# A change to a kernel

A Trainium2 kernel in raw Bass. Each change is traced through the code before it is run; then its result is given, and at the end why.

## The inputs

From the reference program:

~~~python
kernel_name = 'mk_audio_tower_d2_tok_aud1d768_r4_823f70'
~~~

The reference program's inputs, by name, type and shape:

~~~text
x: float32 [16, 40000]
L0_tok_mel_filters: float32 [40, 51]
L0_tok_dct: float32 [13, 40]
L0_tok_w_proj: float32 [13, 192]
L0_tok_b_proj: float32 [192]
L0_attn_w_qkv: float32 [192, 576]
L0_attn_w_proj: float32 [192, 192]
L0_attn_b_proj: float32 [192]
L0_ffn_Wr: float32 [192, 8]
L0_ffn_br: float32 [8]
L0_ffn_Wgu: float32 [8, 192, 384]
L0_ffn_bgu: float32 [8, 384]
L0_ffn_Wd: float32 [8, 192, 192]
L0_ffn_bd: float32 [8, 192]
L1_attn_w_qkv: float32 [576, 192]
L1_attn_b_qkv: float32 [576]
L1_attn_w_proj: float32 [192, 192]
L1_attn_b_proj: float32 [192]
L1_attn_projection: float32 [64, 16]
L1_ffn_router_w: float32 [16, 192]
L1_ffn_w1: float32 [192, 3072]
L1_ffn_w2: float32 [3072, 192]
~~~

## The kernel

This version passes the check below. Parts that the changes do not touch are left out, as marked.

~~~python
# ... lines 1 to 4 stand in the diff
F32 = mybir.dt.float32
ALU = mybir.AluOpType
ACT = mybir.ActivationFunctionType
AX = mybir.AxisListType
B = 16
P = 125
N = 2 * P
G = 2 * B
C = 192
HEADS = 12
DH = C // HEADS
VW = DH + 1
FRAME = 100
BINS = FRAME // 2 + 1
MELS = 40
MFCC = 13
TOPK = 100
E0 = 8
T0 = E0 * C // 128
E1 = 16
T1 = 24
M = 64
EPS_LN = 1e-5
EPS_LOG = 1e-6
# ... lines 29 to 34 stand in the diff
ROUNDS = (TOPK + 7) // 8
WINDOW = 16
AIM = TOPK - WINDOW // 2 - 0.5
GUESS = 0.2833 / 2.7
FULL = 1024.0
SHIFT = (WINDOW - 0.5) / 2
EDGE = (WINDOW / 2) ** 2 - ((WINDOW - 1) / 2) ** 2
SLOPE = 1.0 / (2.7 * 193.2)
FAR = 4096.0
UH = 4
UT = 2 * UH
UNITS = 3 * B
UB = 6
class Chain:
    def __init__(self, eng, sem):
        self.eng, self.sem, self.k = eng, sem, 0
    def start(self):
        self.eng.sem_clear(self.sem)
        self.k = 0
    def mark(self, ins):
        self.k += 1
        ins.then_inc(self.sem, 1)
    def settle(self):
        if self.k:
            self.wait()
    def wait(self, but=0):
# ... lines 61 to 64 left out
def ge(eng, sem, value):
    if isinstance(value, int) and value <= 0:
        return
    eng.wait_ge(sem, value)
# ... lines 69 to 88 left out
UP_AT = 47
DOWN_AT = UP_AT + 3
END_AT = UP_AT + 15
CN_AT = END_AT + 3
CX_AT = CN_AT + 1
CQ_AT = CX_AT + 1
CF_AT = CQ_AT + 2
CC_AT = CF_AT + 6
CO_AT = CC_AT + 1
CT_AT = CO_AT + 1
CP_AT = CT_AT + 1
CEND_AT = CP_AT + 1
SLOTS = 12 * (B - 1) + CEND_AT + 1
GUS, DNS = 3, 4
RING = 4
def slots():
    for T in range(SLOTS):
        yield T, T // 12, T // 4 % 3, T % 4, T // 12 % 2
def at_slot(T, offset):
    b, rest = divmod(T - offset, 12)
    return b if rest == 0 and 0 <= b < B else None
def m0_at(T, offset):
    b, t = divmod(T - offset, 12)
    return (b, t) if 0 <= b < B else None
def has(b):
    return not isinstance(b, int) or 0 <= b < B
def build(nc, d, out):
    with ExitStack() as ctx:
        def sb(name, shape):
            return ctx.enter_context(nc.sbuf_tensor(name, shape, F32))
        def sem(name):
            return ctx.enter_context(nc.semaphore(name))
# ... lines 121 to 127 stand in the diff
        late = sb("late", [128, 2 * 128 * T1 + T1 * C])
        at = [0]
        def phase():
            at[0] = 0
        def own(shape, area=arena):
            n = int(np.prod(shape[1:]))
            at[0] += n
            assert at[0] <= area.shape[1], (at[0], area.shape)
            v = area[0:shape[0], at[0] - n:at[0]]
            names = "abcde"[:len(shape) - 1]
            if len(names) == 1:
                return v
            sizes = {k: x for k, x in zip(names, shape[1:])}
            return v.rearrange(f"p ({' '.join(names)}) -> p {' '.join(names)}", **sizes)
        ones_col = sb("ones_col", [128, 1])
        c_log = sb("c_log", [128, 1])
        c_ln = sb("c_ln", [128, 1])
        phase()
        w["d_1"] = own([128, 2, 128 * T1], late)
        w["d_2"] = own([128, T1, C], late)
        phase()
        frames = own([FRAME, B * N])
        sq = own([2 * BINS, 2, CH])
        lge = own([MELS + 1, 2, CH])
# ... lines 152 to 189 left out
        gate = own([128, 2, N], late)
        tanh = own([128, 2, N], late)
        up = own([128, 2, N], late)
        gc = own([128, 2, N], late)
        ring = own([128, RING, N], late)
        side = ctx.enter_context(nc.sbuf_tensor("side", [P, 2, 3 * UT], mybir.dt.int32))
        lost = ctx.enter_context(nc.sbuf_tensor("lost", [1, 1], mybir.dt.int32))
        badi = ctx.enter_context(nc.sbuf_tensor("badi", [1, 1], mybir.dt.int32))
        mk = pair[0:P, :].bitcast(mybir.dt.bfloat16).rearrange("p (m t n) -> p m t n", m=2, t=UT)
        vaug = sb("vaug", [P, 2, 2, HEADS, VW])
        rsum = sb("rsum", [P, 2, HEADS, 1])
        o_sb = sb("o_sb", [P, 2, 256])
        oT = sb("oT", [128, 2, N])
        lg = sb("lg", [P, 2, 16])
        rep = sb("rep", [P, 2, 16])
        r8 = sb("r8", [P, 2, 8])
        t8 = sb("t8", [P, 2, 8])
        dl = sb("dl", [P, 2, 16])
        el = sb("el", [P, 2, 16])
        em = sb("em", [P, 2, 16])
        den = sb("den", [P, 2, 1])
        rden = sb("rden", [P, 2, 1])
        comb = sb("comb", [P, 2, 16])
        combT = sb("combT", [16, 2, N])
        phase()
        extra = sb("extra", [128, 8 * N + 512])
        act = own([128, 2, N], extra)
# ... lines 217 to 222 stand in the diff
        cbcs = own([128, 2, E1, N])
        hid, gl = (pair[:, 4 * N * i:4 * N * (i + 1)].rearrange("p (a i n) -> p a i n", a=2, i=2)
                   for i in (0, 1))
        phase()
        osb = own([P, 2, 2, C], extra)
        bd2 = sb("bd2", [E0, C])
        bup1 = sb("bup1", [128, T0])
        qT = sb("qT", [128, 2, 2, N])
        bhalf = sb("bhalf", [128, 8])
        qp = sb("qp", [128, 2 * 3, N])
        kp = sb("kp", [P, 2, HEADS * M])
        xTc = sb("xTc", [128, 2, N])
        vc = sb("vc", [P, 2, HEADS, VW])
        wgu = sb("wgu", [128, GUS, 2, 2, 128])
        wdn = sb("wdn", [128, DNS, C])
        cbd = sb("cbd", [128, HEADS // 2, 2 * VW])
        loaded = {n: sem("ld_" + n) for n in ("tok", "a", "b", "c", "d")}
        consts_set, under_set = sem("consts_set"), sem("under_set")
        bd2_set, bhalf_set, bup1_set = sem("bd2_set"), sem("bhalf_set"), sem("bup1_set")
        dft_ps, sq_set = sem("dft_ps"), sem("sq_set")
        mel_ps, log_set = sem("mel_ps"), sem("log_set")
        w_tok_ps, w_tok_set = sem("w_tok_ps"), sem("w_tok_set")
        tok_ps, tok_set = sem("tok_ps"), sem("tok_set")
        stat_step = sem("stat_step")
# ... lines 247 to 250 left out
        xt_ps = [sem(f"xt_ps{i}") for i in range(4)]
        xt_set = [sem(f"xt_set{i}") for i in range(4)]
        qk_ps, qk_set = sem("qk_ps"), sem("qk_set")
        v_ps, v_set = sem("v_ps"), sem("v_set")
        s_ps, s_set = sem("s_ps"), sem("s_set")
        top_step = sem("top_step")
        start_set, step_set = sem("start_set"), sem("step_set")
        signs_set = [sem(f"signs_set{i}") for i in range(4)]
        bad_set, bad_ps, bad_read = sem("bad_set"), sem("bad_ps"), sem("bad_read")
        full_step = sem("full_step")
        e_set, p_set = sem("e_set"), sem("p_set")
        pt_ps, pt_set, pv_ps = sem("pt_ps"), sem("pt_set"), sem("pv_ps")
        rsum_set = [sem("rsum_setA"), sem("rsum_setC")]
        o_set = [sem("o_setA"), sem("o_setC")]
        ot_ps = [sem("ot_psA"), sem("ot_psC")]
        ot_set = [sem("ot_setA"), sem("ot_setC")]
        proj_ps = [sem("proj_psA"), sem("proj_psC")]
        h_set = {k: sem("h_set_" + k) for k in "ABCD"}
        lg_ps = [sem("lg_ps0"), sem("lg_ps1")]
        rt_step = sem("rt_step")
        lg_read = sem("lg_read")
        dl_set = [sem("dl_set0"), sem("dl_set1")]
        el_set = [sem("el_set0"), sem("el_set1")]
        comb_set = [sem("comb_set0"), sem("comb_set1")]
        ct_ps = [sem("ct_ps0"), sem("ct_ps1")]
# ... lines 276 to 281 stand in the diff
        up_ps = [sem("up_ps0"), sem("up_ps1")]
        gate_set, u_set, tanh_set = sem("gate_set"), sem("u_set"), sem("tanh_set")
        gc_set, act_set = sem("gc_set"), sem("act_set")
        gelu_set = sem("gelu_set")
        hid_set = [sem("hid_set0"), sem("hid_set1")]
        down_ps = [sem("down_ps0"), sem("down_ps1")]
        stored = [sem("stored_even"), sem("stored_odd")]
        cq_ps, cq_set = sem("cq_ps"), sem("cq_set")
        cv_ps, cv_set = sem("cv_ps"), sem("cv_set")
        f_ps, f_set = sem("f_ps"), sem("f_set")
        ctx_ps, ctx_set = sem("ctx_ps"), sem("ctx_set")
        co_ps = sem("co_ps")
        block = ctx.enter_context(nc.Block())
# ... lines 295 to 301 stand in the diff
        n_loads = {k: 16 * len(v) for k, v in LOADS.items()}
        n_loads["tok"] += 32
        n_loads["c"] += 48
        MO = {0: dict(ph=1, E=E0, load="b"), 1: dict(ph=3, E=E1, load="d")}
        def ring_value(b, s):
            return 64 * b + (16, 32, 64)[s // RING]
        @block.sync
        def _(sp):
            def load_up(n):
# ... lines 311 to 318 stand in the diff
            def spread_rows(b):
                dr = rows[b % 2]
                sp.wait_ge(ct_set[0], b + 1)
                ge(sp, gc_set, 12 * (b - 1))
                sp.dma_start(dr, combT[0:E0, b % 2, :]).then_inc(row_set[0], 16)
                sp.wait_ge(row_set[0], 16 * (b + 1))
                for s in range(T0):
                    n = 12 * b + s
                    ge(sp, gc_set, n + 1 - RING)
                    dst = ring[:, s % RING, :]
                    if s < E0:
                        sp.dma_start(dst, dr[s:s + 1, :].to_broadcast([128, N])).then_inc(ring_set[s % RING], 16)
                    else:
                        for lo in (0, 1):
                            e = 2 * (s - E0) + lo
                            sp.dma_start(dst[64 * lo:64 * lo + 64, :],
                                         dr[e:e + 1, :].to_broadcast([64, N])).then_inc(ring_set[s % RING], 16)
                    if n + 2 < 12 * B:
# ... lines 337 to 345 stand in the diff
                    for b in range(B):
                        spread_rows(b)
                    sp.wait_ge(h_set["B"], B)
                if k == "tok":
                    sp.dma_start(mel_tok[MELS:MELS + 1, :], d["btok"]).then_inc(loaded["tok"], 16)
                for name in LOADS[k]:
                    sp.dma_start(w[name][:], d[name]).then_inc(loaded[k], 16)
                if k == "c":
                    bias, of = w["c_bqk"], d["c_bqk"]
                    sp.dma_start(bias[:, 0:4], of).then_inc(loaded[k], 16)
                    sp.dma_start(bias[64:128, 4:8], of[0:64, :]).then_inc(loaded[k], 16)
                    sp.dma_start(bias[0:64, 4:8], of[64:128, :]).then_inc(loaded[k], 16)
        @block.gpsimd
        def _(pool):
            pool.memset(lge, 1.0)
            pool.memset(ones_col[:], 1.0)
            pool.memset(c_log[:], EPS_LOG)
            pool.memset(c_ln[:], EPS_LN)
            pool.memset(vaug[:], 1.0)
            pool.memset(vc[:], 1.0)
            pool.memset(cbd[:], 0.0)
            pool.memset(lg[:], -BIG)
            pool.memset(carrier[0:1, 1:4], 0.0)
            pool.memset(t8[:], -BIG).then_inc(consts_set, 1)
            def spread(b, p):
                pool.wait_ge(row_set[1], (b + 1) * 16)
                ge(pool, hid_set[1], (b - 1) * 12)
                pool.tensor_tensor(carrier[0:1, 1:2], carrier[0:1, 2:3], carrier[0:1, 2:3], ALU.add)
# ... lines 374 to 382 left out
        def _(pe):
# ... lines 384 to 407 left out
            for c in range(NCH + 2):
                if c < NCH:
                    ge(pe, sq_set, c - 1)
                    pe.matmul(bank[c % 2][0:2 * BINS, 0:CH], w["dft"][:],
                              frames[:, c * CH:(c + 1) * CH], start=True, stop=True).then_inc(dft_ps, 1)
# ... lines 413 to 430 left out
            pe.wait_ge(under_set, 1)
# ... lines 432 to 455 left out
            def a_flag(n):
# ... lines 457 to 459 left out
                pe.matmul(bank[1][0:1, 2 * N:2 * N + 1], bad[:], ones_col[0:P, :],
# ... lines 461 to 486 left out
                transposes(o_sb[:], dst).then_inc(ot_ps[k], 1)
            def project(k, b, dst, wp):
                pe.wait_ge(ot_set[k], b + 1)
                for half in (0, 1):
                    ins = two_k(dst[0:P, half * C:(half + 1) * C],
                                lambda t: oT[:, t, half * P:half * P + P],
                                lambda t: wp[:, t, :])
                ins.then_inc(proj_ps[k], 1)
            def a_proj(b):
                project(0, b, bank[0], w["a_p"])
            def route(m, b, p):
                E = MO[m]["E"]
                pe.wait_ge(xt_set[MO[m]["ph"]], b + 1)
                if m == 0:
                    token_major(bank[0], b, p, w["b_r"], E, xTb).then_inc(lg_ps[0], 1)
                else:
                    ge(pe, ct_set[1], b)
                    token_major(bank[4], b, p, w["d_r"], E).then_inc(lg_ps[1], 1)
            def comb_transpose(m, b, p):
                pe.wait_ge(comb_set[m], b + 1)
                E = MO[m]["E"]
                for half in (0, 1):
                    ins = pe.transpose(bank[4 * m][0:E, 64 + half * P:64 + half * P + P],
                                       comb[:, half, 0:E], ident[0:P, 0:P])
# ... lines 511 to 518 stand in the diff
                ins.then_inc(up_ps[0], 1)
            def m0_down(b, s):
                D = bank[6]
                if s == 0:
                    ge(pe, h_set["B"], b)
                    pe.wait_ge(ct_set[0], b + 1)
                    for half in (0, 1):
                        pe.matmul(D[0:P, half * C:(half + 1) * C],
                                  combT[0:E0, b % 2, half * P:half * P + P], bd2[:],
                                  start=half == 0, stop=False, skip_group_check=True)
                n = 12 * b + s
                pe.wait_ge(wdn_set[n % DNS], 16 * (n // DNS + 1))
                pe.wait_ge(hid_set[0], n + 1)
                for half in (0, 1):
                    ins = pe.matmul(D[0:P, half * C:(half + 1) * C],
                                    hid0[:, s % 2, half * P:half * P + P], wdn[:, n % DNS, :],
                                    start=False, stop=s == 11, skip_group_check=True)
                ins.then_inc(down_ps[0], 1)
            bd = w["c_bd"]
            def c_qk(b, i):
                if i == 0:
                    pe.wait_ge(xt_set[2], b + 1)
                    ge(pe, h_set["C"], b)
                else:
                    pe.wait_ge(cq_set, 4 * b + 2)
# ... lines 544 to 600 left out
            for T, i, g, s, p in slots():
                new, after, old, last = (unit(i, g, p, k) for k in (0, -1, 5, 6))
# ... lines 603 to 614 left out
                if new:
                    a_scores(new, s)
# ... lines 617 to 626 left out
                step = m0_at(T, DOWN_AT)
                if step:
                    m0_down(*step)
                step = m0_at(T, CQ_AT)
                if step:
                    b, t = step
# ... lines 633 to 665 left out
                step = m0_at(T, UP_AT)
                if step:
                    m0_up(*step)
            def m1_up(b, p, s):
                ge(pe, gelu_set, 12 * b + s - 2)
                for i in (0, 1):
                    at = 128 * (2 * s + i)
                    ins = two_k(bank[1 + s % 3][:, i * N:(i + 1) * N],
                                lambda t: w["d_1"][:, t, at:at + 128], lambda t: xT[:, p, t, :])
                ins.then_inc(up_ps[1], 1)
            def m1_down(b, p, s):
# ... lines 677 to 680 left out
                for i in (0, 1):
                    for half in (0, 1):
                        ins = pe.matmul(D[0:P, half * C:(half + 1) * C],
                                        hid[:, s % 2, i, half * P:half * P + P], w["d_2"][:, 2 * s + i, :],
# ... lines 685 to 712 left out
        def _(sc):
            sc.wait_ge(consts_set, 1)
            for c in range(NCH + 1):
# ... lines 716 to 720 left out
                if c >= 1:
# ... lines 722 to 724 left out
                    sc.activation(lge[0:MELS, k % 2, :], bank[4][0:MELS, 0:CH], ACT.Ln,
                                  bias=c_log[0:MELS, :]).then_inc(log_set, 1)
            def norm_std(ph):
                sc.wait_ge(stat_set[ph], B)
                sc.activation(std[:], mv[ph][:, :, 1:2], ACT.Sqrt, bias=c_ln[0:P, :]).then_inc(std_set[ph], 1)
# ... lines 730 to 765 left out
            def a_count(u, k, part):
# ... lines 767 to 779 left out
                for t in range(4 * part, 4 * part + 4):
                    ins = sc.activation(mk[:, n_par(u), t, :] if k == 3 else junk[:, t, :],
                                        s_sb[:, ub, t, 0:N], ACT.Sign,
                                        bias=thr[:, (n_par(u) + k + 1) % 2, k, t:t + 1],
                                        scale=-1.0, accum_out=signs[:, k, t:t + 1])
# ... lines 785 to 792 left out
            def a_exp(u, s):
                n, ub = u[3:]
                ge(sc, p_set, UH * n + s - 1)
                for half in (0, 1):
                    t = 2 * s + half
                    ins = sc.activation(e_sb[:, s % 2, half, :], s_sb[:, ub, t, 0:N], ACT.Exp,
                                        bias=nmx[:, ub, t:t + 1], scale=float(DH) ** -0.5)
# ... lines 800 to 820 left out
            def b_std(b):
                sc.wait_ge(stat_set[1], b + 1)
                ge(sc, rstd_set[1], b)
                sc.activation(std[:, 2 * b:2 * b + 2, :], mv[1][:, 2 * b:2 * b + 2, 1:2], ACT.Sqrt,
                              bias=c_ln[0:P, :]).then_inc(std_set[1], 1)
            def c_std(b):
                sc.wait_ge(stat_set[2], b + 1)
                sc.activation(std[:, 2 * b:2 * b + 2, :], mv[2][:, 2 * b:2 * b + 2, 1:2], ACT.Sqrt,
                              bias=c_ln[0:P, :]).then_inc(std_set[2], 1)
            def c_x_copy(b):
                sc.wait_ge(xt_ps[2], b + 1)
                ge(sc, cq_ps, 2 * b)
                ge(sc, cv_ps, b)
                sc.copy(xTc[:, 0, :], bank[0][:, 0:N])
                sc.copy(xTc[:, 1, :], bank[0][:, N:2 * N]).then_inc(xt_set[2], 1)
            def c_qk(b, i):
                sc.wait_ge(cq_ps, 2 * b + i + 1)
                ge(sc, f_ps, 6 * b)
                for tile in (0, 1):
                    sc.activation(qT[:, i, tile, :], bank[7][:, tile * N:(tile + 1) * N], ACT.Identity,
                                  bias=bhalf[:, (0, 1, 2, 7)[2 * i + tile]:(1, 2, 3, 8)[2 * i + tile]],
                                  scale=float(DH) ** -0.25).then_inc(cq_set, 1)
            def c_v(b):
                sc.wait_ge(cv_ps, b + 1)
                ge(sc, ctx_ps, b)
                for half in (0, 1):
                    ins = sc.copy(vc[:, half, :, 0:DH],
                                  bank[1][0:P, half * C:(half + 1) * C].rearrange("p (a d) -> p a d", a=HEADS))
# ... lines 849 to 861 stand in the diff
                    o_copy(0, i - 3, bank[0])
                b = at_slot(T, CX_AT + 1)
                if b is not None:
                    c_x_copy(b)
                step = m0_at(T, CQ_AT + 1)
                if step and step[1] < 2:
                    c_qk(*step)
                b = at_slot(T, CQ_AT + 1)
                if b is not None:
                    c_v(b)
                b = at_slot(T, CP_AT)
                if b is not None:
                    o_copy(1, b, bank[7])
                counted, k = (unit(i, g, p, 4 - s), 3 - s) if s else (unit(i, g, p, 4), 3)
                if counted and s:
                    a_count(counted, k, 0)
                was = (old, s - 2) if s >= 2 else (last, s + 2)
                if was[0]:
                    a_pt(*was)
                if new:
                    a_s(new, s)
                if counted:
                    if s == 0:
                        a_count(counted, k, 0)
                    a_count(counted, k, 1)
                if s == 2 and after:
                    a_qk(after)
                if g == 2 and s == 1 and has(i):
                    a_v(i, p)
                b = at_slot(T, X_AT - 1)
                if b is not None:
                    b_std(b)
                b = at_slot(T, END_AT + 1)
                if b is not None:
                    c_std(b)
                b = at_slot(T, X_AT)
                if b is not None:
                    x_copy(1, b, b % 2, [(up_ps[0], 12 * (b - 1))], xTb)
                b = at_slot(T, LG_AT + 1)
                if b is not None:
                    r_exp(0, b)
                if g == 1 and s == 3 and has(i + 1):
                    x_copy(0, i + 1, 1 - p, [(v_ps, i), (qk_ps, 3 * i)])
# ... lines 905 to 913 stand in the diff
                    if first:
                        x_copy(3, 0, 0, [])
                        r_exp(1, 0)
                        ct_copy(1, 0, 0)
                        send_row(0, 0)
                    for s in range(12):
                        sc.wait_ge(up_ps[1], 12 * b + s + 1)
                        ge(sc, hid_set[1], 12 * b + s - 1)
                        sc.activation(gl[:, s % 2, :, :].rearrange("p i n -> p (i n)"),
                                      bank[1 + s % 3][:, 0:2 * N],
                                      ACT.Gelu_apprx_tanh).then_inc(gelu_set, 1)
                        if s == 9 and not first:
                            store(b - 1, 1 - p)
                        if not last:
                            if s == 1:
                                x_copy(3, b + 1, 1 - p, [(up_ps[1], 12 * b)])
                            if s == 3:
                                r_exp(1, b + 1)
                            if s == 6:
                                ct_copy(1, b + 1, 1 - p)
                                send_row(b + 1, 1 - p)
                batches(sc, body)
            moe()
            store(B - 1, 1)
            for p in (0, 1):
                sc.wait_ge(stored[p], 8 * B)
        @block.vector
# ... lines 941 to 946 stand in the diff
            dv.memset(xnb[:, :, C:C + 1], 1.0)
            dv.memset(o_sb[:, :, C:C + 1], 1.0).then_inc(under_set, 1)
            dv.wait_ge(consts_set, 1)
            stats = Chain(dv, stat_step)
            def carry():
                dv.memset(carrier[0:1, 0:1], 0.0)
            def token_statistics(b):
                for half in (0, 1):
                    stats.mark(dv.bn_stats(st6[:, half, :], hb[:, half, :]))
                stats.wait()
                for half in (0, 1):
                    stats.mark(dv.bn_aggr(mvb[:, half, :], st6[:, half, :]))
                stats.wait()
                dv.tensor_copy(mv[0][:, bass.ds(2 * b, 2), :], mvb[:]).then_inc(stat_set[0], 1)
            def norm_rstd(ph):
                dv.wait_ge(std_set[ph], 1)
                dv.reciprocal(rstd[ph][:], std[:]).then_inc(rstd_set[ph], 1)
                dv.wait_ge(rstd_set[ph], 1)
            def normalise(ph, b, p):
                ge(dv, xt_ps[ph], b - 1)
                for half in (0, 1):
                    g = 2 * b + half
                    ins = dv.tensor_scalar(xn[:, p, half, 0:C], h[:, g, :], mv[ph][:, g, 0:1],
                                           rstd[ph][:, g, :], ALU.subtract, ALU.mult)
                ins.then_inc(xn_set[ph], 1)
            def add_experts(b):
                dv.wait_ge(down_ps[0], 12 * b + 12)
                hv = h[:, 2 * b:2 * b + 2, :].rearrange("p g c -> p (g c)")
                dv.tensor_tensor(hv, hv, bank[6][0:P, 0:2 * C], ALU.add).then_inc(h_set["B"], 1)
            def add_to_h(ph, b, acc, ready, value, hs):
                dv.wait_ge(ready, value)
                hv = h[:, 2 * b:2 * b + 2, :].rearrange("p g c -> p (g c)")
                dv.tensor_tensor(hv, hv, acc[0:P, 0:2 * C], ALU.add).then_inc(hs, 1)
# ... lines 980 to 1001 left out
            dv.tensor_scalar(bhalf[:], w["c_bqk"][:], float(DH) ** -0.25, None, ALU.mult).then_inc(bhalf_set, 1)
            dv.tensor_scalar(bup1[:], w["b_bu"][:], 1.0, None, ALU.add).then_inc(bup1_set, 1)
            dv.tensor_scalar(bd2[:], w["b_bd"][:], 2.0, None, ALU.mult).then_inc(bd2_set, 1)
# ... lines 1005 to 1007 left out
            scale = float(DH) ** -0.5
            def a_steps(b, g, p):
# ... lines 1010 to 1030 left out
                top.link(dv.tensor_scalar(miss, count, -1.0, middle, ALU.mult, ALU.add))
# ... lines 1032 to 1040 left out
                top.mark(dv.tensor_tensor(width, width, miss, ALU.mult))
                top.mark(dv.tensor_copy(ends[:, q, :, 1:4, :], ends[:, 1 - q, :, 0:3, :]))
                top.wait(but=1)
                top.link(dv.tensor_tensor(width, width, inverse, ALU.mult))
                dv.tensor_tensor(flat(thr[:, q, 1:4, :]), t, width, ALU.add).then_inc(step_set, 1)
            def a_start_and_rank(u, r):
# ... lines 1047 to 1055 left out
                if r:
# ... lines 1057 to 1062 left out
                    top.mark(dv.tensor_tensor(tied[:, 0:four], mks[:, 0:four], mks[:, four:2 * four], ALU.mult))
                    top.mark(dv.tensor_scalar(rank[:, m, :], signs[:, 3, :], 0.5, TOPK - 1.0 - N / 2,
                                              ALU.mult, ALU.add))
                    top.wait(but=1)
                    top.mark(dv.tensor_tensor(tied[:, four:four + two], tied[:, 0:two], tied[:, two:four], ALU.mult))
                if u:
# ... lines 1069 to 1071 left out
                    top.mark(dv.scalar_tensor_tensor(way, s_sb[:, ub, :, N], -1.0 / N, mx, ALU.mult, ALU.add))
                if r:
                    top.wait(but=3 if u else 0)
                    top.mark(dv.tensor_scalar(tied[:, four + two:2 * four], tied[:, four:four + two], 0.0, None,
                                              ALU.is_equal, ALU.add, accum_out=ties[:]))
                    top.mark(dv.scalar_tensor_tensor(places, rank[:, m, :], WINDOW - 1.0, rank[:, m, :],
                                                     ALU.subtract, ALU.mult))
                    top.wait(but=1)
                    top.mark(dv.tensor_scalar(limit, ties[:], -SHIFT, EDGE, ALU.mult, ALU.add))
                if u:
                    top.wait(but=3 if r else 0)
                    top.mark(dv.scalar_tensor_tensor(first, way, GUESS - 1.0, mx, ALU.mult, ALU.add))
                    top.mark(dv.tensor_scalar(nmx[:, ub, :], mx, -scale, None, ALU.mult))
                if r:
                    top.wait(but=2 if u else 0)
                    top.mark(dv.tensor_scalar(spots[:], places, limit, None, ALU.is_ge, ALU.add, accum_out=outside))
                if u:
                    top.wait(but=2 if r else 1)
                    top.mark(dv.scalar_tensor_tensor(end[:, T_LO, :], way, -FAR * SLOPE, first, ALU.mult, ALU.add))
                if r:
                    top.wait(but=1 if u else 0)
                    ge(dv, bad_ps, nr)
                    dv.scalar_tensor_tensor(bad[:], outside, FULL, ties[:],
                                            ALU.mult, ALU.add).then_inc(bad_set, 1)
                if u:
                    top.wait()
                    dv.scalar_tensor_tensor(end[:, T_HI, :], way, FAR * SLOPE, first,
                                            ALU.mult, ALU.add).then_inc(start_set, 1)
# ... lines 1100 to 1106 left out
            def a_full(u):
                n, ub = u[3:]
                m = n_par(u)
                with dv.If_ne(flag, 0):
                    full.start()
                    for t in range(UT):
                        full.mark(dv.tensor_scalar(mk[:, m, t, :], s_sb[:, ub, t, 0:N],
                                                   thr[:, m, 3, t:t + 1], -0.5, ALU.is_lt, ALU.add))
                    full.wait()
                    full.link(dv.tensor_reduce(tiny[:, 0, :], mk[:, m, :, :], AX.X, ALU.add))
                    full.link(dv.tensor_scalar(rank[:, m, :], tiny[:, 0, :], TOPK - 1.0 - N / 2, None,
                                               ALU.add))
                    full.link(dv.tensor_scalar(lost[:], badi[:], FULL, None, ALU.is_ge))
                    dv.reg_load(flag, lost[0:1, 0:1])
                    with dv.If_ne(flag, 0):
                        with dv.Fori(0, UT) as t:
# ... lines 1123 to 1129 left out
                            full.link(dv.tensor_scalar(mk[:, m, bass.ds(t, 1), :].rearrange("p o n -> p (o n)"),
                                                       s_sb[:, ub, bass.ds(t, 1), 0:N].rearrange("p o n -> p (o n)"),
                                                       m8[:, at:at + 1], -0.5, ALU.is_le, ALU.add))
# ... lines 1133 to 1141 left out
            def a_top(u, s):
# ... lines 1143 to 1146 left out
                if s % 2 == 0:
                    top.link(dv.scalar_tensor_tensor(work, mk[:, m, 2 * s:2 * s + 4, :], BIG,
                                                     s_sb[:, ub, 2 * s:2 * s + 4, 0:N], ALU.mult, ALU.min))
# ... lines 1150 to 1158 left out
            def a_picked(u, s):
                top.wait()
                top.mark(dv.tensor_tensor(picked, hot[:, 2 * s - 2:2 * s + 2, :], m16, ALU.mult))
            def a_thresholds(u, s):
                top.wait()
                top.mark(dv.tensor_reduce(kth[:, 2 * s - 2:2 * s + 2], picked, AX.X, ALU.add))
            def a_keep(u, s):
# ... lines 1166 to 1169 left out
                for half in (0, 1):
                    t = 2 * s + half
                    ins = dv.scalar_tensor_tensor(p_sb[:, s % 2, half, :], s_sb[:, ub, t, 0:N],
                                                  kth[:, t:t + 1], e_sb[:, s % 2, half, :],
                                                  ALU.is_ge, ALU.mult)
                ins.then_inc(p_set, 1)
            def divide(k, b, src, ready, value):
# ... lines 1177 to 1184 left out
                dv.tensor_tensor(o_sb[:, :, 0:C].rearrange("p g (a d) -> p g a d", a=HEADS), v[:, :, :, 0:DH],
                                 rsum[:].to_broadcast([P, 2, HEADS, DH]),
                                 ALU.mult).then_inc(o_set[k], 1)
# ... lines 1188 to 1214 left out
            def router_weights(m, b, steps):
# ... lines 1216 to 1219 left out
                steps.link(dv.scalar_tensor_tensor(em[:, :, 0:E], rep[:, :, 0:E], BIG / 2, el[:, :, 0:E],
                                                   ALU.is_gt, ALU.mult))
                steps.link(dv.tensor_reduce(den[:], em[:, :, 0:E], AX.X, ALU.add))
                steps.link(dv.reciprocal(rden[:], den[:]))
                ge(dv, ct_ps[m], b)
                if m == 0:
                    steps.link(dv.tensor_scalar(rden[:], rden[:], 0.5, None, ALU.mult))
                dv.tensor_tensor(comb[:, :, 0:E], em[:, :, 0:E],
                                 rden[:].to_broadcast([P, 2, E]), ALU.mult).then_inc(comb_set[m], 1)
            def b_normalise(b):
# ... lines 1230 to 1234 left out
                for half in (0, 1):
                    g = 2 * b + half
                    ins = dv.tensor_scalar(xnb[:, half, 0:C], h[:, g, :], mv[1][:, g, 0:1],
                                           rstd[1][:, g, :], ALU.subtract, ALU.mult)
                ins.then_inc(xn_set[1], 1)
            def c_normalise(b):
# ... lines 1241 to 1244 left out
                for half in (0, 1):
                    g = 2 * b + half
                    ins = dv.tensor_scalar(xnb[:, half, 0:C], h[:, g, :], mv[2][:, g, 0:1],
                                           rstd[2][:, g, :], ALU.subtract, ALU.mult)
                ins.then_inc(xn_set[2], 1)
            def c_feature(b, u):
                dv.wait_ge(f_ps, 6 * b + u + 1)
                F = bank[7]
                if u < 3:
                    if u == 0:
                        ge(dv, co_ps, b)
                    dst, src = qp[:, 2 * u:2 * u + 2, :].rearrange("q i n -> q (i n)"), F[:, 0:2 * N]
                elif u == 4:
                    dst, src = kp[:, :, 512:768], F[0:P, 0:512].rearrange("p (a n) -> p a n", a=2)
                else:
                    if u == 3:
                        ge(dv, ctx_ps, b)
                    dst, src = kp[:, (u - 3) // 2, 0:512], F[0:P, 0:512]
                dv.tensor_scalar(dst, src, 0.0, EPS_RELU, ALU.max, ALU.add).then_inc(f_set, 1)
            def c_context(b):
                dv.wait_ge(ctx_ps, b + 1)
                ge(dv, co_ps, b)
                v = bank[7][:, 0:HEADS * VW].rearrange("q (t i w) -> q t i w", t=HEADS // 2, i=2)
                for i in (0, 1):
                    ins = dv.tensor_copy(cbd[64 * i:64 * i + 64, :, i * VW:(i + 1) * VW],
                                         v[64 * i:64 * i + 64, :, i, :])
                ins.then_inc(ctx_set, 1)
            def m0_first(b, s):
# ... lines 1273 to 1299 stand in the diff
                dv.wait_ge(u_set, n + 1)
                ge(dv, down_ps[0], n - 1)
                dv.scalar_tensor_tensor(hid0[:, s % 2, :], up[:, s % 2, :], 1.0 - LIMIT,
                                        act[:, s % 2, :], ALU.max, ALU.mult).then_inc(hid_set[0], 1)
            routing = Chain(dv, rt_step)
            for T, i, g, s, p in slots():
                old, last = unit(i, g, p, 5), unit(i, g, p, 6)
                was, new = m0_at(T, UP_AT + 2), m0_at(T, UP_AT + 1)
                if s == 0 and old:
                    a_load_flag(old)
                b = at_slot(T, LG_AT + 1)
                if b is not None:
                    router(0, b, routing)
                ended = at_slot(T, END_AT)
                if ended is not None:
                    add_experts(ended)
                if new:
                    m0_first(*new)
                step = m0_at(T, CF_AT + 1)
                if step:
                    b, t = step
                    if t < 6:
                        c_feature(b, t)
                    elif t == 6:
                        c_context(b)
                    elif t == 7:
                        divide(1, b, bank[7], co_ps, b + 1)
                if ended is not None:
                    statistics(2, ended)
                b = at_slot(T, CEND_AT)
                if b is not None:
                    add_to_h(3, b, bank[7], proj_ps[1], b + 1, h_set["C"])
                if s == 0:
                    if last:
                        a_keep(last, 3)
                    a_steps(i, g, p)
                    if old:
                        a_full(old)
                        a_hot(old)
                if s == 2 and old:
                    a_keep(old, 1)
                if g == 2 and s == 2 and has(i - 2):
                    divide(0, i - 2, bank[4], pv_ps, 12 * (i - 1))
                if old:
                    a_top(old, s)
                    if s % 2:
                        a_picked(old, s)
                if was:
# ... lines 1348 to 1355 stand in the diff
                    a_keep(old, s - 1)
                if s == 1:
                    a_start_and_rank(unit(i, g, p, 1), unit(i, g, p, 4))
                if s == 3 and unit(i, g, p, 4):
                    a_flag(unit(i, g, p, 4))
                if g == 0 and s == 2 and has(i - 3):
                    add_to_h(1, i - 3, bank[0], proj_ps[0], i - 2, h_set["A"])
                b = at_slot(T, X_AT - 1)
                if b is not None:
                    b_normalise(b)
                if g == 1 and s == 1 and has(i + 1):
                    normalise(0, i + 1, 1 - p)
                b = at_slot(T, CN_AT)
                if b is not None:
                    c_normalise(b)
                b = at_slot(T, LG_AT + 2)
                if b is not None:
                    router_weights(0, b, routing)
            def m1_hidden(b, p, s):
                dv.wait_ge(gelu_set, 12 * b + s + 1)
                ge(dv, down_ps[1], 12 * b + s - 1)
                if s == 0:
                    dv.wait_ge(bc_set, b + 1)
                if s < 4:
# ... lines 1380 to 1382 left out
                dv.tensor_tensor(hid[:, s % 2, :, :], gl[:, s % 2, :, :], c, ALU.mult).then_inc(hid_set[1], 1)
            def finish(b, p):
                dv.wait_ge(down_ps[1], 12 * b + 12)
                ge(dv, stored[p], 8 * (b - p))
                dv.tensor_tensor(osb[:, p, :, :].rearrange("p g c -> p (g c)"),
                                 h[:, bass.ds(2 * b, 2), :].rearrange("p g c -> p (g c)"),
                                 bank[5 + p][0:P, 0:2 * C], ALU.add).then_inc(h_set["D"], 1)
# ... lines 1390 to 1411 left out
def _pack(a, bias=None):
    z = np.zeros((256, a.shape[1]), a.dtype)
    z[:a.shape[0]] = a
    if bias is not None:
        z[a.shape[0]] = bias
# ... lines 1417 to 1425 left out
def kernel(x, L0_tok_mel_filters, L0_tok_dct, L0_tok_w_proj, L0_tok_b_proj, L0_attn_w_qkv,
# ... lines 1427 to 1429 left out
    from concourse import bacc
    from concourse.bass_utils import run_bass_kernel_spmd
    a = {}
    x = np.asarray(x)
    a["frames"] = x.reshape(G, P, 160)[:, :, :FRAME].transpose(2, 0, 1).reshape(FRAME, B * N)
# ... lines 1435 to 1438 left out
    a["btok"] = np.asarray(L0_tok_b_proj)[None]
# ... lines 1440 to 1448 left out
    wgu = np.asarray(L0_ffn_Wgu).transpose(1, 0, 2)
    bgu = np.asarray(L0_ffn_bgu)
    a["b_r"] = _pack(np.asarray(L0_ffn_Wr), np.asarray(L0_ffn_br))
    a["b_g"] = _pack(wgu[:, :, :C].reshape(C, E0 * C)[:, order])
    a["b_u"] = _pack(wgu[:, :, C:].reshape(C, E0 * C)[:, order])
    a["b_bg"] = bgu[:, :C].ravel()[order].reshape(T0, 128).T
    a["b_bu"] = bgu[:, C:].ravel()[order].reshape(T0, 128).T
    a["b_d"] = np.asarray(L0_ffn_Wd).reshape(E0 * C, C)[order].reshape(T0, 128, C).transpose(1, 0, 2)
    a["b_bd"] = np.asarray(L0_ffn_bd)
# ... lines 1458 to 1462 left out
    a["c_bqk"] = z.reshape(4, 128).T
# ... lines 1464 to 1471 left out
    a["d_1"] = _pack(np.asarray(L1_ffn_w1))
    a["d_2"] = np.asarray(L1_ffn_w2).reshape(T1, 128, C).transpose(1, 0, 2)
    nc = bacc.Bacc("TRN2", target_bir_lowering=False, num_devices=1)
    arrays, aps = {}, {}
    for name, v in a.items():
        arrays["in_" + name] = np.ascontiguousarray(v)
        aps[name] = nc.dram_tensor("in_" + name, v.shape, F32, kind="ExternalInput").ap()
    y = nc.dram_tensor("out_h", (B, P, 2, C), F32, kind="ExternalOutput").ap()
# ... lines 1480 to 1482 left out
~~~

## The check

Each version is built for the chip and then run in the instruction-level simulator with its race detector on. The run must end, and the outputs must be finite and agree with the reference within bounds. A version can fail by a data race, a semaphore race, a deadlock, NaN or inf, wrong values, a read of memory that it has not written, or a refusal by the build. The simulator fills memory that was never written with NaN and refuses most reads of bytes that still belong to an earlier tile.

## Change 1, to the kernel above

~~~diff
--- before.py
+++ after.py
@@ -1,4 +1,5 @@
 from contextlib import ExitStack
+import math
 import numpy as np
 import concourse.bass as bass
 from concourse import mybir
@@ -29,6 +30,7 @@
 EPS_RELU = 1e-3
 ALPHA = 1.702
 LIMIT = 7.0
+TOP = 1.0 + math.tanh(ALPHA / 2 * LIMIT)
 BIG = 3.0e38
 CH = 2 * N
 NCH = B * N // CH
@@ -121,7 +123,7 @@
         bank = [ctx.enter_context(nc.psum_tensor(f"bank{i}", [128, 512], F32)) for i in range(8)]
         pair = sb("pair", [128, 8 * N])
         w = {name: sb("w_" + name, list(ap.shape)) for name, ap in d.items()
-             if name not in ("frames", "btok", "d_1", "d_2", "c_bqk", "b_g", "b_u", "b_d")}
+             if name not in ("frames", "btok", "d_1", "d_2", "c_bqk", "b_g", "b_u", "b_d", "b_bg")}
         w["c_bqk"] = sb("w_c_bqk", [128, 8])
         h = sb("h", [P, G, C])
         arena = sb("arena", [128, UB * UT * (N + 1)])
@@ -217,6 +219,7 @@
         hid0 = own([128, 2, N], extra)
         xTb = own([128, 2, 2, N], extra)
         xnb = own([P, 2, 256], extra)
+        gate_bias = nc.dram_tensor("gate_bias_rows", [T0, 128], F32, kind="Internal").ap()
         rows = nc.dram_tensor("comb_rows", [2, E0, N], F32, kind="Internal").ap()
         phase()
         crows = own([1, E1 * N])
@@ -276,6 +279,7 @@
         ct_set = [sem("ct_set0"), sem("ct_set1")]
         row_set = [sem("row_set0"), sem("row_set1")]
         bc_set = sem("bc_set")
+        gb_set = sem("gb_set")
         wgu_set = [sem(f"wgu_set{i}") for i in range(GUS)]
         wdn_set = [sem(f"wdn_set{i}") for i in range(DNS)]
         ring_set = [sem(f"ring_set{i}") for i in range(RING)]
@@ -295,7 +299,7 @@
         LOADS = {
             "tok": ["dct", "wtok", "dft", "mel2"],
             "a": ["iota", "ident", "a_qk", "a_v", "a_p"],
-            "b": ["b_r", "b_bg", "b_bu", "b_bd"],
+            "b": ["b_r", "b_bu", "b_bd"],
             "c": ["c_qk", "c_v", "c_bd", "c_p"],
             "d": ["d_r", "d_1", "d_2"],
         }
@@ -311,8 +315,11 @@
                 ge(sp, up_ps[0], n + 1 - GUS)
                 s = n % 12
                 for i, name in enumerate(("b_g", "b_u")):
-                    sp.dma_start(wgu[:, n % GUS, i, :, :],
-                                 d[name][:, :, 128 * s:128 * s + 128]).then_inc(wgu_set[n % GUS], 16)
+                    sp.dma_start(wgu[:, n % GUS, i, 0, :],
+                                 d[name][:, 0, 128 * s:128 * s + 128]).then_inc(wgu_set[n % GUS], 16)
+                    sp.dma_start(wgu[0:64, n % GUS, i, 1, :],
+                                 d[name][0:64, 1, 128 * s:128 * s + 128]).then_inc(wgu_set[n % GUS], 16)
+                sp.dma_start(wgu[64:65, n % GUS, 0, 1, :], gate_bias[s:s + 1, :]).then_inc(wgu_set[n % GUS], 16)
             def load_down(n):
                 ge(sp, down_ps[0], n + 1 - DNS)
                 sp.dma_start(wdn[:, n % DNS, :], d["b_d"][:, n % 12, :]).then_inc(wdn_set[n % DNS], 16)
@@ -337,9 +344,13 @@
                         load_up(n + 2)
                     if n + 1 < 12 * B:
                         load_down(n + 1)
+            sp.dma_start(gate_bias, d["b_bg"].rearrange("p s -> s p"),
+                         allow_slow_non_contiguous=True).then_inc(gb_set, 16)
             sp.dma_start(frames, d["frames"]).then_inc(loaded["tok"], 16)
             for k in ("tok", "a", "b", "c", "d"):
                 if k == "d":
+                    sp.wait_ge(gb_set, 16)
+                    sp.wait_ge(under_set, 1)
                     load_up(0)
                     load_up(1)
                     load_down(0)
@@ -511,8 +522,9 @@
                 ins.then_inc(ct_ps[m], 1)
             def m0_up(b, s):
                 n = 12 * b + s
-                pe.wait_ge(wgu_set[n % GUS], 32 * (n // GUS + 1))
+                pe.wait_ge(wgu_set[n % GUS], 80 * (n // GUS + 1))
                 ge(pe, u_set, n)
+                ge(pe, tanh_set, n)
                 for i in (0, 1):
                     ins = two_k(bank[5][:, i * N:(i + 1) * N],
                                 lambda t: wgu[:, n % GUS, i, t, :], lambda t: xTb[:, b % 2, t, :])
@@ -849,13 +861,21 @@
                 ins.then_inc(cv_set, 1)
             def m0_tanh(b, s):
                 n = 12 * b + s
-                sc.wait_ge(gate_set, n + 1)
+                sc.wait_ge(up_ps[0], n + 1)
+                ge(sc, gate_set, n - 1)
+                sc.activation(tanh[:, s % 2, :], bank[5][:, 0:N], ACT.Tanh, scale=ALPHA / 2).then_inc(tanh_set, 1)
+            def m0_gate(b, s):
+                n = 12 * b + s
+                sc.wait_ge(tanh_set, n + 1)
                 ge(sc, act_set, n - 1)
-                sc.activation(tanh[:, s % 2, :], gate[:, s % 2, :], ACT.Tanh,
-                              scale=ALPHA / 2).then_inc(tanh_set, 1)
+                sc.activation(gate[:, s % 2, :], tanh[:, s % 2, :], ACT.Identity,
+                              bias=ones_col[:]).then_inc(gate_set, 1)
             sc.wait_ge(bhalf_set, 1)
             for T, i, g, s, p in slots():
                 new, after, old, last = (unit(i, g, p, k) for k in (0, -1, 5, 6))
+                fresh = m0_at(T, UP_AT + 1)
+                if fresh:
+                    m0_tanh(*fresh)
                 if old:
                     a_exp(old, s)
                 if g == 0 and s == 0 and has(i - 3):
@@ -905,9 +925,8 @@
                 b = at_slot(T, COMB_AT)
                 if b is not None:
                     ct_copy(0, b, b % 2)
-                step = m0_at(T, UP_AT + 1)
-                if step:
-                    m0_tanh(*step)
+                if fresh:
+                    m0_gate(*fresh)
             def moe():
                 norm_std(3)
                 def body(b, p, first, last):
@@ -941,6 +960,7 @@
         def _(dv):
             dv.memset(xn[:, :, :, C:256], 0.0)
             dv.memset(xnb[:, :, C:256], 0.0)
+            dv.memset(wgu[64:128, :, :, 1, :], 0.0)
             dv.memset(o_sb[:, :, C:256], 0.0)
             dv.drain()
             dv.memset(xn[:, :, :, C:C + 1], 1.0)
@@ -1273,27 +1293,20 @@
                 n = 12 * b + s
                 U = bank[5]
                 dv.wait_ge(up_ps[0], n + 1)
-                ge(dv, gc_set, n - 1)
-                ge(dv, tanh_set, n - 1)
-                dv.tensor_scalar(gate[:, s % 2, :], U[:, 0:N], w["b_bg"][:, s:s + 1], LIMIT,
-                                 ALU.add, ALU.min).then_inc(gate_set, 1)
+                dv.wait_ge(ring_set[s % RING], ring_value(b, s))
+                ge(dv, act_set, n - 1)
+                dv.scalar_tensor_tensor(gc[:, s % 2, :], U[:, 0:N], LIMIT, ring[:, s % RING, :],
+                                        ALU.min, ALU.mult).then_inc(gc_set, 1)
                 ge(dv, hid_set[0], n - 1)
                 dv.tensor_scalar(up[:, s % 2, :], U[:, N:2 * N], bup1[:, s:s + 1], LIMIT + 1.0,
                                  ALU.add, ALU.min).then_inc(u_set, 1)
-            def m0_weigh(b, s):
+            def m0_act(b, s):
                 n = 12 * b + s
                 dv.wait_ge(gate_set, n + 1)
-                dv.wait_ge(ring_set[s % RING], ring_value(b, s))
-                ge(dv, act_set, n - 1)
-                dv.tensor_tensor(gc[:, s % 2, :], gate[:, s % 2, :], ring[:, s % RING, :],
-                                 ALU.mult).then_inc(gc_set, 1)
-            def m0_act(b, s):
-                n = 12 * b + s
-                dv.wait_ge(tanh_set, n + 1)
                 dv.wait_ge(gc_set, n + 1)
                 ge(dv, hid_set[0], n - 1)
-                dv.scalar_tensor_tensor(act[:, s % 2, :], tanh[:, s % 2, :], 1.0, gc[:, s % 2, :],
-                                        ALU.add, ALU.mult).then_inc(act_set, 1)
+                dv.scalar_tensor_tensor(act[:, s % 2, :], gate[:, s % 2, :], TOP, gc[:, s % 2, :],
+                                        ALU.min, ALU.mult).then_inc(act_set, 1)
             def m0_hidden(b, s):
                 n = 12 * b + s
                 dv.wait_ge(act_set, n + 1)
@@ -1348,8 +1361,6 @@
                     m0_act(*was)
                 if old and s % 2:
                     a_thresholds(old, s)
-                if new:
-                    m0_weigh(*new)
                 if was:
                     m0_hidden(*was)
                 if old and s % 2:
~~~

### Trace

1. The diff in order.
- `import math` and `TOP = 1 + tanh(ALPHA/2*LIMIT)`.
- `w` loses `b_bg`. A DRAM tensor `gate_bias_rows` [12,128] and semaphore `gb_set` appear.
- `LOADS["b"]` loses `b_bg`.
- `load_up` issues five DMAs in place of two, to `wgu` rows 0:128 (t=0), 0:64 (t=1) and row 64 (gate only).
- SP fills `gate_bias` by a transposing access pattern and waits on `gb_set` and `under_set` before `load_up(0)`.
- `m0_up` waits for 80s and for `tanh_set`.
- ACT: `m0_tanh` reads `bank[5]` at the slot's head. `m0_gate` adds 1 at its end.
- DVE: memset of `wgu[64:128,:,:,1,:]`. `m0_first` forms `gc`, `m0_weigh` is gone, and `m0_act` uses `min(gate, TOP) * gc`.

2. Does every byte of `wgu` get written before the PE reads it? Tile t=0 has all 128 rows from one DMA. Tile t=1 has rows 0:64 from DMA, and row 64 of i=0 from `gate_bias`. Row 64 of i=1 and rows 65:128 come from the DVE memset. All three slots are covered by its `:`. C=192 puts weight rows 128..191 in t=1 rows 0..63, so 64 rows suffice. Row 192 is t=1 row 64, where `xnb[:, :, C:C+1]` is 1.0 and the later columns are 0. The `b_r` path already carries its bias in that row through `xTb`. The up half gets a zero there and still adds `bup1`.

3. Can the memset land on top of row 64's DMA? The memset precedes `dv.drain()`, and `under_set` is incremented on a memset after the drain. SP does `sp.wait_ge(under_set, 1)` before `load_up(0)`, so the order is fixed. DVE reaches that increment without needing SP, hence no cycle.

4. Counts on `wgu_set`: two names times two DMAs plus one is five, or 80 per load. n=0,1,2 use slots 0,1,2 with wait 80, n=3 waits 160 on slot 0, and n=191 (slot 2, 191//3=63) waits 5120. Can load 3's increments satisfy load 0's wait? Load 3 first waits `up_ps[0] >= 1`, and `m0_up(0)` has by then passed its wait for 80. That is a full completion count, so mixing is excluded.

5. `gate_bias`: source `b_bg` is [128,12], and `"p s -> s p"` gives [12,128], matching `[T0,128]`. The outer dimension 12 gives k=12 with 128 four-byte runs each, far under 65,535. The flag `allow_slow_non_contiguous=True` is the builder's matter; nothing printed contradicts it. Row s holds bias[128s..128s+127], the column order of `b_g` under the same `order`. The readback is guarded by `gb_set >= 16`. `n_loads` is computed from `LOADS`, so the dropped name lowers the "b" count consistently. Any use of `w["b_bg"]` in omitted lines cannot be seen; the one printed use is removed.

6. Bank 5 against PE writes. `m0_up(n)` waits `u_set >= n` and `tanh_set >= n`. The `gc` read and the `up` read are both on DVE, whose queue is strict FIFO, with `u_set` on the later one. The ACT read is covered by `tanh_set`. For n=1 both are 1: step 0's readers have finished. For n=191 both are 191. At the handover to m1 the chain gate, act, hid, down, `h_set["B"]` covers the ACT read.

7. Can ACT and DVE read bank 5 together? Nothing orders the two. The Trainium skill's PSUM page says reads against reads on one bank and quadrant raise `PSUM_COLLISION` on silicon. As ordinary memory accesses two reads do not conflict, and any value they yield in a simulator without that collision is right. Whether the race detector flags read pairs is not shown by any printed line. This stays open as the main hazard.

8. Buffer reuse, with two slots each.
- `tanh[n%2]`: rewritten after `gate_set >= n-1`, meaning gate n-2 has read it.
- `gate[n%2]`: rewritten after `act_set >= n-1`, so act n-2 is done.
- `gc[n%2]`: rewritten after the same `act_set >= n-1`.
- `up`: guarded by `hid_set[0] >= n-1`.
- `act`: keeps its `hid_set[0]` wait.

For n=2 each wait is 1, so step 0 is over. The waits removed with the old `m0_first` (`gc_set`, `tanh_set` at n-1) protected DVE's old write of `gate`, which DVE no longer makes. ACT's same-engine read of `tanh` waits `tanh_set >= n+1`.

9. Ring: the `ring_set` wait moved into `m0_first`, with the same value. SP reuses a slot after `gc_set >= n+1-RING`; `gc` is still the sole printed reader and increments after its read. `rows` reuse by `gc_set >= 12*(b-1)` still means batch b-2 is consumed.

10. Deadlock from the earlier positions? Take step n at slot T=48+n. ACT's head waits on PE's `m0_up(n)` in slot T-1, which waits for DVE's `m0_first(n-1)` and ACT's `m0_tanh(n-1)`, both in slot T-1. `m0_act(n-1)` in DVE slot T needs `m0_gate(n-1)` at the end of ACT slot T-1. Each edge goes to earlier work.

DVE's ring wait for n needs SP past `load_down(n)`, wanting `down_ps[0] >= n-3`. Down n-4 runs in PE slot T-2, its hidden value in an earlier DVE slot. For s=0 the ring also needs `ct_copy(0,b)` at `COMB_AT`, whose value is in the left-out lines. `router_weights` runs after the old `m0_weigh` in a slot, so LG_AT+2 must be below 48. If COMB_AT were exactly 48, ACT's slot work before the copy could want DVE's later work. That cannot be decided here; the row's round trip through DRAM makes an earlier COMB_AT the natural placement.

11. Arithmetic. Before: g=min(U+b,7), act=(tanh(0.851g)+1)·(g·ring). Now U contains b, `gc`=min(U,7)·ring, and the factor is min(1+tanh(0.851U), 1+tanh(5.957)). Since tanh is monotone, the two are equal to rounding. `ones_col` is 1.0, set by pool before `consts_set`, which ACT awaits. For large U tanh saturates at 1 and the clamp applies.

12. Operand legality: `scalar_tensor_tensor` reads one PSUM input (`U`) and one SBUF input (`ring`). ACT may read PSUM. SBUF shrinks by 12 floats per partition and one semaphore is added. The DMA shapes [128,128], [64,128] and [1,128] match on both sides.

13. Weighing: no certain fault emerges. The riskiest new access is `m0_tanh` reading `bank[5]`. `ge(pe, tanh_set, n)` closes it against the PE, but its overlap with DVE's read is unordered. The hidden `COMB_AT` is a lesser doubt. The forecast is a pass, with a bank conflict as the leading alternative.

Verdict before the run: it passes the check (chance of passing: 77 in 100).

### Result

The version failed with a data race.

~~~text
PsumBankConflict: PSUM bank conflict (core 0): DVE READ(bank5) and the earlier Activation READ(bank5) both use PSUM bank 5, partitions 0-31, and nothing orders them: the earlier instruction is Activation instruction #503 and engine DVE is only synchronized with Activation instructions through #497.
Prior Instruction I-11371 : ACT Activation wait:S[up_ps0]>=1 out=[dt.float32@late_set+8242:[[10752, 128], [1, 250]]] in=[dt.float32@bank5_set:[[512, 128], [1, 250]], 0, 0.851, 0] func=ActivationFunctionType.Tanh  update:S[tanh_set]++1
Current Instruction I-19191 : DVE TensorScalarPtr wait:S[ring_set0]>=16 out=[dt.float32@late_set+9242:[[10752, 128], [1, 250]]] in=[dt.float32@bank5_set:[[512, 128], [1, 250]], 7, dt.float32@late_set+9742:[[10752, 128], [1, 250]]] op0=AluOpType.min reverse0=False op1=AluOpType.mult reverse1=False apply_transpose=False is_tensor_scalar_addr=False is_scalar_tensor_tensor=True is_tensor_tensor_scan=False negate_second_output=False  update:S[gc_set]++1
~~~

## Trying a fix

Step 7 left this open. The message's ACT Tanh and DVE TensorScalarPtr are its `m0_tanh` and `m0_first` reads of `bank[5]`, here with waits `up_ps0>=1` and `ring_set0>=16`; DVE is synchronized only through Activation #497, short of #503. DVE must wait for the count of `tanh_set` that covers its step.

~~~diff
--- before.py
+++ after.py
@@ -1294,4 +1294,5 @@
                 U = bank[5]
                 dv.wait_ge(up_ps[0], n + 1)
+                dv.wait_ge(tanh_set, n + 1)
                 dv.wait_ge(ring_set[s % RING], ring_value(b, s))
                 ge(dv, act_set, n - 1)
~~~

The wait puts both DVE reads of step n after the ACT read. The next ACT read follows `up_ps[0]`, which the PE raises only after `u_set` covers those DVE reads, so the reverse order holds too. The new risk is a cycle: DVE now needs ACT's slot head, but the printed ACT work before that head needs only earlier DVE work. Left-out lines and a fault hidden behind this first-step stop keep some doubt; a pass is likely. Chance of passing: 87 in 100.

The patched version passed the check.

The run confirms that `dv.wait_ge(tanh_set, n + 1)` orders the pair and that no deadlock follows in the simulator; the patched version was not run on a chip. This cures the fault and keeps all of the change. It gives up any overlap of the ACT tanh with DVE's two reads of one step, and leaves the `up_ps[0]` wait redundant. A wait by `m0_tanh` for `u_set` at n + 1 is another place to order them; it was not run.

## Why change 1 failed

The deciding rule is on the Trainium skill's PSUM page: two engines on one bank and quadrant at once collide, reads included. Before the change ACT waited for `gate_set` and read `gate` in SBUF, so DVE alone read this bank in the step. On a chip an overlap ends with status 1004 and mostly wrong read data. Not run on a chip.

The trace in hindsight. The forecast was wrong. Step 7 found the exact pair and stated that "Nothing orders the two", then left it open because "two reads do not conflict" as ordinary accesses and no printed line showed the detector flagging read pairs. The skill's PSUM page counts reads against reads as a collision, and the two equal waits on `up_ps[0]` leave the pair unordered, which was enough to forecast a failure.

Step 13 says rightly that `ge(pe, tanh_set, n)` closes the ACT read against the PE and that its overlap with DVE's read is unordered. Its false step is that no certain fault emerges: it then ranked an unordered pair below a pass.

Step 6 holds, and the patched version rests on it: the PE's wait for `u_set` puts the next step's ACT read after DVE's reads of this one. Step 8 holds as well: the removed `gc_set` and `tanh_set` waits held DVE's old write of `gate` until its two readers, DVE and ACT, had finished.

To carry over. When a change makes a second engine read a PSUM bank directly, look for a wait that orders it against every other engine's access to that bank and quadrant, reads included; two equal waits on the same producer's semaphore order neither reader against the other.
